# A change to a kernel

A Trainium2 kernel in raw Bass. Each change is traced through the code before it is run; then its result is given, and at the end why.

## The inputs

From the reference program:

~~~python
kernel_name = 'mk_conv_preact_d2_conv_nchw16_c7ac28'
_drawn_inputs = setup_inputs
def setup_inputs(seed: int = 0):
    np.random.seed(seed)
    _w = jnp.asarray
    def _rec_inputs():
        import jax
        import jax.numpy as jnp
        _gk = jax.random.key(seed)
        x = -0.000125 + 0.9999 * jax.random.normal(jax.random.fold_in(_gk, 1), (8, 16, 512, 512), jnp.float32)
        return x
    x = _rec_inputs()
    def _L0_conv_setup():
        import jax, jax.numpy as jnp
        import numpy as np
        from jax import lax
        K = 3
        P = 1
        _CONV_PAD = K - 1 - P
        def _rconv(a, w):
            return lax.conv_general_dilated(a, w, window_strides=(1, 1), padding=[(_CONV_PAD, _CONV_PAD), (_CONV_PAD, _CONV_PAD)], dimension_numbers=('NCHW', 'OIHW', 'NCHW'))
        key = jax.random.key(seed)
        k1, k2, k3, k4, k5 = jax.random.split(key, 5)
        N, C_IN, C_OUT, H, W = (8, 16, 16, 512, 512)
        x = jax.random.normal(k1, (N, C_IN, H, W), dtype=jnp.float32)
        scale = 1.0 / np.sqrt(C_IN * K * K)
        w_real = jax.random.normal(k2, (C_IN, C_OUT, K, K), dtype=jnp.float32) * scale
        w_imag = jax.random.normal(k3, (C_IN, C_OUT, K, K), dtype=jnp.float32) * scale
        b_real = jax.random.normal(k4, (C_OUT,), dtype=jnp.float32) * scale
        b_imag = jax.random.normal(k5, (C_OUT,), dtype=jnp.float32) * scale
        return {'x': x, 'w_real': w_real, 'w_imag': w_imag, 'b_real': b_real, 'b_imag': b_imag}
    _L0_conv_all = _L0_conv_setup()
    _L0_conv_in = {k: v for k, v in _L0_conv_all.items() if k in ('w_real', 'w_imag', 'b_real', 'b_imag', )}
    del _L0_conv_all
    def _L1_conv_setup():
        import jax, jax.numpy as jnp
        import numpy as np
        from jax import lax
        KERNEL_SIZE = 15
        def _mean_filter(x, k):
            B, C, H, W = x.shape
            pad = k // 2
            kh = jnp.ones((1, 1, k, 1), x.dtype) / k
            kw = jnp.ones((1, 1, 1, k), x.dtype) / k
            xr = x.reshape(B * C, 1, H, W)
            y = lax.conv_general_dilated(xr, kh, (1, 1), [(pad, pad), (0, 0)])
            y = lax.conv_general_dilated(y, kw, (1, 1), [(0, 0), (pad, pad)])
            return y.reshape(B, C, H, W)
        key = jax.random.key(seed)
        x = jax.random.normal(key, (8, 16, 512, 512), dtype=jnp.float32)
        return {'x': x}
    _L1_conv_all = _L1_conv_setup()
    _L1_conv_in = {k: v for k, v in _L1_conv_all.items() if k in ()}
    del _L1_conv_all
    return {
        "x": x,
        "L0_conv_w_real": _L0_conv_in["w_real"],
        "L0_conv_w_imag": _L0_conv_in["w_imag"],
        "L0_conv_b_real": _L0_conv_in["b_real"],
        "L0_conv_b_imag": _L0_conv_in["b_imag"],
    }
def setup_inputs(seed=0):
    import zlib
    import numpy as np
    out = dict(_drawn_inputs(seed))
    spreads = {}
    factors = {'L0_conv_b_real': 200.0, 'L0_conv_b_imag': 200.0}
    for name, (base, spread) in spreads.items():
        noise = np.random.default_rng([zlib.crc32(name.encode()), seed]).standard_normal(out[name].shape)
        drawn = base * np.exp(spread * noise) if base else spread * noise
        out[name] = jnp.asarray(drawn.astype(out[name].dtype))
    for name, factor in factors.items():
        out[name] = (out[name] * factor).astype(out[name].dtype)
    return out
~~~

## The kernel

This version passes the check below. Parts that the changes do not touch are left out, as marked.

~~~python
import itertools
from contextlib import ExitStack
import numpy as np
import concourse.bass as bass
from concourse import mybir
F32 = mybir.dt.float32
F16 = mybir.dt.float16
ALU = mybir.AluOpType
ACT = mybir.ActivationFunctionType
P = 128
B, C, H, W = 8, 16, 512, 512
HB = P // C
HL = HB // 2
HP = P // 2
T = H // HB
# ... lines 16 to 20 left out
R = K // 2
# ... lines 22 to 30 left out
PRIMED = 1
# ... lines 32 to 38 left out
NG = 4
# ... lines 40 to 112 left out
def build(nc, x, w_real, w_imag, b_real, b_imag, tab, bd_dram, out):
    x_v = x.rearrange("b c (s hl t) w -> b s c hl (t w)", s=2, hl=HL)
    out_v = out.rearrange("b c (s hl t) w -> b s c hl (t w)", s=2, hl=HL)
    with ExitStack() as ctx:
        def sb(name, shape, dt=F32):
            return ctx.enter_context(nc.sbuf_tensor(name, shape, dt))
        def sem(name):
            return ctx.enter_context(nc.semaphore(name))
        img = sb("img", [P, T, W])
        tb = {n: sb(n, list(tab[n].shape), tab[n].dtype) for n in TABLES if n not in IN_DRAM}
        vmat = sb("vmat", [NV, 12, NV], F16)
        cosw, sinw = tb["cosw"][:, :, QUARTER:], tb["cosw"][:, :, 0:HALF]
        arena = sb("arena", [P, 12 * W])
# ... lines 126 to 135 left out
        ob_all = sb("ob_all", [P, NS * 2 * W])
        ob = [ob_all[:, s * 2 * W:(s + 1) * 2 * W].rearrange("p (r w) -> p r w", r=2) for s in range(NS)]
        term_row = [[ob[s][:, i, :].rearrange("p (a j) -> p a j", a=2) for i in range(2)] for s in range(2)]
        q_row = [ob[2][:, s, :].rearrange("p (a j) -> p a j", a=2) for s in range(2)]
        stage = [ob_all[:, s * 3 * W:(s + 1) * 3 * W].bitcast(F16) for s in range(2)]
        assert GROUP_T * REC <= 6 * W
        vbase, vrow, vterm = q_row[0], q_row[1], term_row[0]
        hv = [sb(f"hv{l}", [NV, 2, HZ], F16) for l in range(2)]
        bd_all = sb("bd_all", [P, NG, REC], F16)
        bd = [bd_all[:, s].rearrange("p (j m) -> p j m", j=12) for s in range(NG)]
        flat_bd = bd_all[:].rearrange("p s r -> p (s r)").bitcast(F32)
        turn_mat = {n: flat_bd[:, i * P:(i + 1) * P]
                    for i, n in enumerate(("ident", "neg_ident", "neg_prev", "next_"))}
        uvw = [flat_bd[:, W + i * 12 * C:W + (i + 1) * 12 * C].rearrange("p (j c) -> p j c", j=12)
               for i in range(2)]
        wrap_mat = [sb(f"wrap_mat{s}", [P, P], F16) for s in range(NG)]
        wrap_row = sb("wrap_row", [P, W], F16)
        wrap_high = sb("wrap_high", [P, W], F16)
        block_mat = sb("block_mat", [P, 9, P])
        kappa = sb("kappa", [P, 3, T, 2])
# ... lines 156 to 161 stand in the diff
        mean_row = sb("mean_row", [P, C])
        edge = sb("edge", [P, 8])
        stat = sb("stat", [P, T, 6])
        parity_mean = stat[:, :, 1:6:3]
        sc = sb("sc", [P, 28])
        xt_ps = ctx.enter_context(nc.psum_tensor("xt_ps", [P, 8, P], F16))
        h_ps = ctx.enter_context(nc.psum_tensor("h_ps", [P, 2, W], F32))
        p0_own = [ctx.enter_context(nc.psum_tensor(f"p0_{i}", [P, W], F32)) for i in range(3)]
        p0 = [p0_own[0][:], h_ps[:, 1], p0_own[1][:], p0_own[2][:]]
        p1 = ctx.enter_context(nc.psum_tensor("p1", [P, W], F32))
        p2 = ctx.enter_context(nc.psum_tensor("p2", [P, W], F32))
        uv_ps, c_ps = p0[2], p0[3]
        c_tab = c_ps[:, P:4 * P].rearrange("p (i t a) -> p i t a", i=3, a=2)
        turned_ps = [h_ps[:, s, :].rearrange("p (k m) -> p k m", k=NQ) for s in range(2)]
        tab_in, w_in, zeroed = sem("tab_in"), sem("w_in"), sem("zeroed")
        setup_chain, setup_done = sem("setup_chain"), sem("setup_done")
        vmat_spaced, vmat_in = sem("vmat_spaced"), sem("vmat_in")
# ... lines 179 to 184 left out
        vg_done, vxt_made, vxt_kept, vh_made, vh_kept = (sem("vg_done"), sem("vxt_made"), sem("vxt_kept"),
                                                         sem("vh_made"), sem("vh_kept"))
        v_mixed, v_rows, v_stacked, v_high, v_wrap = (sem("v_mixed"), sem("v_rows"), sem("v_stacked"),
                                                      sem("v_high"), sem("v_wrap"))
        v_means, v_meant, kappa_made, c_made, c_kept = (sem("v_means"), sem("v_meant"), sem("kappa_made"),
                                                        sem("c_made"), sem("c_kept"))
        known_made = sem("known_made")
        vg_split, vh_split = sem("vg_split"), sem("vh_split")
        bd_made = sem("bd_made")
        bd_stored = [sem(f"bd_stored{s}") for s in range(2)]
        bd_in = [sem(f"bd_in{s}") for s in range(NG)]
        g_done, g_split, xt_made, xt_kept, h_made, h_kept, h_split = (
            sem("g_done"), sem("g_split"), sem("xt_made"), sem("xt_kept"), sem("h_made"), sem("h_kept"),
            sem("h_split"))
        p1_half, p2_half, p0_half = sem("p1_half"), sem("p2_half"), sem("p0_half")
        mix_step = sem("mix_step")
# ... lines 201 to 208 stand in the diff
        moved, presummed, head_ready, tail_ready = sem("moved"), sem("presummed"), sem("head_ready"), sem("tail_ready")
        head_chain, tail_chain = sem("head_chain"), sem("tail_chain")
        mats_ready, mean_made, mean_spread = sem("mats_ready"), sem("mean_made"), sem("mean_spread")
        mean_kept, bordered = sem("mean_kept"), sem("bordered")
        turned, high_done, low_done, banded = sem("turned"), sem("high_done"), sem("low_done"), sem("banded")
        row_kept = sem("row_kept")
        row_out = sem("row_out")
        stored = [sem(f"stored{s}") for s in range(NS)]
        flat = img[:, T - SCRATCH:T, :].rearrange("p t w -> p (t w)")
        raw = [flat[:, i * 144:(i + 1) * 144].rearrange("p (o a b) -> p o a b", o=C, a=3) for i in range(2)]
        vraw = [flat[:, (2 + i) * 144:(3 + i) * 144].rearrange("p (o a b) -> p o a b", o=C, a=3)
                for i in range(2)]
        aa = flat[:, 576:864].rearrange("p (r f o b) -> p r f o b", r=2, f=3, o=C)
        base = flat[:, 864:1152].rearrange("p (f j o) -> p f j o", f=3, j=6)
        spaced = flat[:, 1152:1152 + 6 * NV].rearrange("p (j m) -> p j m", j=6)
        spaced16 = flat[:, 1440:1440 + 6 * NV].bitcast(F16).rearrange("p (j m) -> p j m", j=12)
# ... lines 225 to 235 left out
        def row_matrices(engine, link, room, terms):
            scr, full = room
            for j in terms:
# ... lines 239 to 243 left out
                link(engine.tensor_tensor(full, scr, part(0), ALU.add))
                link(engine.tensor_tensor(scr, part(2), trig(1), ALU.mult))
                link(engine.tensor_tensor(full, scr, full, ALU.add))
# ... lines 247 to 250 left out
        def _(sp):
            for n in TABLES:
                if n not in IN_DRAM:
                    sp.dma_start(tb[n][:], tab[n]).then_inc(tab_in, 16)
            sp.wait_ge(zeroed, 1)
            for i, wr in enumerate((w_real, w_imag)):
                w_flat = wr.rearrange("i o a b -> i (o a b)")
                for k in range(2):
                    sp.dma_start(flat[k * HP:(k + 1) * HP, i * 144:(i + 1) * 144],
                                 w_flat.unsqueeze(1).broadcast_to([C, HL, 144])).then_inc(w_in, 16)
                for k in range(3):
                    sp.dma_start(flat[32 * k:32 * k + C, (2 + i) * 144:(3 + i) * 144], w_flat).then_inc(w_in, 16)
            for i, br in enumerate((b_real, b_imag)):
                sp.dma_start(sc[0:HP:HL, 20 + i:21 + i], br.rearrange("(c o) -> c o", o=1)).then_inc(w_in, 16)
            def load(b, k):
                for i in range(2):
                    sp.dma_start(img[i * HP:(i + 1) * HP, k * CHUNK:(k + 1) * CHUNK, :].rearrange("p t w -> p (t w)"),
                                 x_v[b, i, :, :, k * CHUNK * W:(k + 1) * CHUNK * W]).then_inc(loaded[k], 16)
            def store(b, j, s):
                sp.wait_ge(row_out, PRIMED + b * T + j * 2 + 2)
                for i in range(2):
                    sp.dma_start(out_v[b, i, :, :, j * (2 * W):(j + 1) * (2 * W)],
# ... lines 273 to 275 left out
            sp.wait_ge(vmat_spaced, 1)
            for k in range(3):
                sp.dma_start(vmat[k * C:(k + 1) * C, :, :].rearrange("p j m -> p (j m)"),
                             spaced16[32 * k:32 * k + C, :, :].rearrange("p j m -> p (j m)")).then_inc(vmat_in, 16)
            sp.wait_ge(vmat_in, 48)
            sp.wait_ge(setup_done, 1)
            for k in range(NCH - SCRATCH // CHUNK, NCH):
                load(0, k)
            for g in range(T // GROUP_T):
                sp.wait_ge(bd_made, g + 1)
                sp.dma_start(bd_dram[g * GROUP_T:(g + 1) * GROUP_T].rearrange("t p r -> p t r"),
                             stage[g % 2][:, 0:GROUP_T * REC].rearrange("p (t r) -> p t r", t=GROUP_T)
                             ).then_inc(bd_stored[g % 2], 16)
            for s in range(2):
                sp.wait_ge(bd_stored[s], 8 * (T // GROUP_T))
            sp.dma_start(tail, tab["hilbert_kernel"]).then_inc(bias_in, 16)
            def matrices(b):
                def fetch(t, s):
                    sp.dma_start(bd_all[:, s], bd_dram[t]).then_inc(bd_in[s], 16)
                    sp.dma_start(wrap_mat[s][:], tab["wrap_h16"][t]).then_inc(bd_in[s], 16)
                sp.wait_ge(uv_summed, PRIMED + (b + 1) * NCH)
                for t in range(NG):
                    fetch(t, t)
                with sp.Fori(1, T // NG) as i:
                    for s in range(NG):
                        sp.wait_ge(p0_ready, b * T + i * NG + (PRIMED + s - NG + 1))
                        fetch(i * NG + s, s)
            def refill(b, k):
                last = (k + 1) * CHUNK - 1
                if last < T - K:
                    sp.wait_ge(moved, b * NDIFF + last + 1)
                elif last <= T - R - 2:
                    sp.wait_ge(turned, b * T + last + R + 2)
                else:
                    sp.wait_ge(row_out, PRIMED + b * T + last + 1)
                load(b + 1, k)
            with sp.Fori(0, B - 1) as b:
                matrices(b)
                for j in range(T // 2):
                    store(b, j, j % NS)
                    if j == 4:
                        sp.wait_ge(turned, b * T + 1)
                        sp.dma_start(tail, tab["hilbert_kernel"]).then_inc(bias_in, 16)
                    k = (j - 5) // 2
                    if j >= 5 and j % 2 == 1 and k <= NCH - 3:
                        refill(b, k)
# ... lines 322 to 327 left out
            for s in range(NS):
                sp.wait_ge(stored[s], PRIMED + 32 * B * USES[s])
        @block.tensor
        def _(pe):
            mm = nc.tensor.matmul
            pe.wait_ge(tab_in, 16 * len(tb))
            def group_mean(n):
                pe.wait_ge(s_mean, n)
                mm(c_ps[:, 16:17], tb["group_mean"][:], sc[:, 0:1], start=True, stop=True).then_inc(s_gmean, 1)
            def group_variance(n):
                pe.wait_ge(s_dev, n)
                mm(c_ps[:, 17:18], tb["group_mean"][:], sc[:, 3:4], start=True, stop=True).then_inc(s_gvar, 1)
# ... lines 340 to 347 left out
            def hilbert(dst, cols, rows=P):
                for a in range(2):
                    for half in range(2):
                        k = 2 * (1 - a) + half
                        for i, (lx, lt) in enumerate(((0, 0), (0, 1), (1, 0))):
                            m = mm(dst(a), xT[:, 4 * lx + k, 0:rows], tb["hilbert16"][:, lt, k, 0:cols],
                                   start=(half == 0 and i == 0), stop=(half == 1 and i == 2))
                return m
            def product(dst, mat, j, parts, start, stop):
                for i, (lm, lp) in enumerate(((0, 0), (0, 1), (1, 0))):
                    m = mm(dst, mat(6 * lm + j), parts(lp), start=start and i == 0, stop=stop and i == 2)
                return m
            def edge_terms(mat, rows):
                def add(c0, c1, j, z, first, last):
                    for i, (lm, lp) in enumerate(((0, 0), (0, 1), (1, 0))):
                        m = mm(c_ps[0:rows, c0:c1], mat(6 * lm + j), z(lp), start=first and i == 0,
                               stop=last and i == 2, skip_group_check=True)
# ... lines 365 to 369 left out
                add(0, 4, 3, opp(0), True, False)
                add(2, 6, 5, opp(2), False, False)
                add(2, 4, 2, same(2), False, False)
                return add(2, 4, 4, same(4), False, True)
            def sum_row(b, k, s, r, row, start=False, stop=False):
# ... lines 375 to 378 left out
                m = mm(uv_ps[0:NV, :], w, img[:, row, :], start=start, stop=stop)
# ... lines 380 to 385 left out
            def front_turn(n, s):
                pe.wait_ge(g_split, PRIMED + n + 1)
                pe.wait_ge(xt_kept, PRIMED + n)
                turn(gp[s]).then_inc(xt_made, 1)
            def front_hilbert(n):
                pe.wait_ge(xt_kept, PRIMED + n + 1)
                pe.wait_ge(h_split, PRIMED + n)
                hilbert(lambda a: h_ps[:, 0, a * HALF:(a + 1) * HALF], HALF).then_inc(h_made, 1)
            def layer0(b):
                pe.wait_ge(s_scale, b * 2 + 1)
                mm(c_ps[0:NV, 18:20], tb["to_virtual"][:], sc[:, 8:10], start=True, stop=True).then_inc(s_vsum, 1)
                pe.wait_ge(kappa_made, b + 1)
                for i in range(3):
                    for f in range(3):
                        m = mm(c_tab[:, i], block_mat[:, 3 * i + f, :], kappa[:, f], start=(f == 0), stop=(f == 2))
# ... lines 401 to 409 left out
                pe.wait_ge(xt_kept, PRIMED + b * T + 1)
# ... lines 411 to 415 left out
                for pt, jg, jh in ((p1[:], 2, 3), (p2[:], 4, 5), (p0[0], 0, 1)):
# ... lines 417 to 421 left out
                def front(i, s, first):
                    n = b * T + i * NG + s
                    if first * NG + s + 1 < T:
                        front_hilbert(n + 1)
                    if first * NG + s + 2 < T:
                        front_turn(n + 2, (s + 2) % NG)
                def mix(i, s, first):
                    n = b * T + i * NG + s
                    def low(h, j):
                        return bd[s][h * HP:(h + 1) * HP, j, :]
                    def g_part(h, l):
                        return gp[s][h * HP:(h + 1) * HP, l, :]
                    def h_part(h, l):
                        return hp[s % 2][h * HP:(h + 1) * HP, l]
                    def half_terms(bank, j, i3, half, opens, closes):
                        lm, lp = ((0, 0), (0, 1), (1, 0))[i3]
                        for own in (True, False):
                            out_half = half if own else 1 - half
                            m = mm(bank[out_half * HP:(out_half + 1) * HP, :],
                                   low(half, 6 * lm + (j if own else j + 1)),
                                   (g_part if own else h_part)(half, lp),
                                   start=opens and i3 == 0, stop=closes and i3 == 2, skip_group_check=True)
# ... lines 444 to 487 stand in the diff
                pe.wait_ge(v_means, b + 1)
                for j in range(3):
                    m = mm(c_ps[:, 40 + 2 * j:42 + 2 * j], tb["from_virtual"][:, j, :], vmean[:], start=True, stop=True)
                m.then_inc(v_meant, 1)
                mix(0, 0, 0)
                for s in range(1, NG):
                    front(0, s, 0)
                    if s == NG - 1:
                        pe.wait_ge(known_made, b + 1)
                    mix(0, s, 0)
                with pe.Fori(1, T // NG - 1) as i:
                    for s in range(NG):
                        front(i, s, 1)
                        mix(i, s, 1)
                for s in range(NG):
                    front(T // NG - 1, s, T // NG - 1)
# ... lines 504 to 506 left out
            def layer1(b, follow):
                def turn_row(u, *terms):
                    for k in range(NQ):
                        for i, (mat, row) in enumerate(terms):
                            m = mm(turned_ps[u % 2][:, k, :], row[:, k * P:(k + 1) * P], mat,
# ... lines 512 to 526 left out
                def box_row(u):
                    pe.wait_ge(low_done, b * T + u + 1)
                    pe.wait_ge(row_out, PRIMED + b * T + u)
                    for k in range(NQ):
                        lo, hi = max(k * P - R, 0), min(k * P + P + R, W)
                        for l in range(2):
                            m = mm(p0[0][:, lo:hi], parts[u % 2][:, l, k, :],
                                   tb["band16"][:, lo - k * P + R:hi - k * P + R],
                                   start=(u == 0 and k == 0 and l == 0),
                                   stop=(u == T - 1 and k == NQ - 1 and l == 1), skip_group_check=True)
# ... lines 537 to 541 left out
                mm(c_ps[:, 24:24 + C], sc[:, 24:25].broadcast_to([P, P]), mean_in[:], start=True, stop=True).then_inc(mean_spread, 1)
# ... lines 543 to 564 left out
            with pe.Fori(0, B - 1) as b:
                layer0(b)
                layer1(b, True)
            layer0(B - 1)
            layer1(B - 1, False)
        @block.scalar
        def _(act):
            def copy(out_, in_):
                return nc.scalar.activation(out_, in_, ACT.Identity)
            def deviation(n):
                act.wait_ge(s_var, n)
                nc.scalar.activation(sc[:, 5:6], sc[:, 4:5], ACT.Sqrt).then_inc(s_sd, 1)
            act.wait_ge(setup_done, 1)
            with act.Fori(0, B) as b:
                deviation(b * 2 + 1)
                act.wait_ge(s_scale, b * 2 + 1)
                act.wait_ge(row_out, PRIMED + b * T)
                def normalise(i, s, first=1):
                    n = b * T + i * NG + s
                    if first > 0:
                        act.wait_ge(p0_ready, PRIMED + n - (NG - 1))
                    row = parity(img[:, i * NG + s, :])
                    act.wait_ge(g_split, PRIMED + n)
                    nc.scalar.activation(halves(gp[s][:, 0, :]), row, ACT.Identity, bias=sc[:, 9:10], scale=sc[:, 8:9])
                    nc.scalar.activation(halves(g32), row, ACT.Identity,
                                         bias=sc[:, 9:10], scale=sc[:, 8:9]).then_inc(g_done, 1)
                def keep_turned(n):
                    act.wait_ge(xt_made, n + 1)
                    act.wait_ge(h_made, PRIMED + n)
                    nc.scalar.activation(xT.rearrange("p k (s m) -> p k s m", s=2)[:, :, ::-1, :],
                                         xt_ps[:].rearrange("p k (s m) -> p k s m", s=2),
                                         ACT.Identity).then_inc(xt_kept, 1)
                def keep_hilbert(n, s, first=1):
                    act.wait_ge(h_made, PRIMED + n + 1)
                    if first * NG + s > 1:
                        act.wait_ge(p0_ready, PRIMED + n - 1)
                    nc.scalar.activation(hp[s % 2][:, 0], halves(h_ps[:, 0]), ACT.Identity,
                                         scale=1.0 / TAB_SCALE).then_inc(h_kept, 1)
                def add_half_row(n, t, s):
                    act.wait_ge(half_made, n + 1)
                    for a in range(2):
                        row = img[:, t, a:W:2]
                        ins = nc.scalar.activation(row, row, ACT.Identity, bias=half_row[:, s, a:a + 1])
                    ins.then_inc(x1_whole, 1)
                normalise(0, 0, 0)
                act.wait_ge(s_vscale, b + 1)
                act.wait_ge(uv_summed, PRIMED + (b + 1) * NCH)
                for dst in (halves(gp[3][0:NV, 0, :]), vbase[0:NV]):
                    ins = nc.scalar.activation(dst, parity(uv_ps[0:NV, :]), ACT.Identity,
                                               bias=sc[0:NV, 13:14], scale=sc[0:NV, 12:13])
                ins.then_inc(vg_done, 1)
                act.wait_ge(vxt_made, b + 1)
                copy(xT[:, :, 0:NV], xt_ps[:, :, 0:NV]).then_inc(vxt_kept, 1)
                normalise(0, 1, 0)
                act.wait_ge(vh_made, b + 1)
                nc.scalar.activation(hv[0][:, :, 0:HALF + NZ], h_ps[0:NV, :, 0:HALF + NZ],
# ... lines 621 to 625 left out
                def slot(i, s, first):
                    n = b * T + i * NG + s
                    t = first * NG + s
# ... lines 629 to 632 left out
                    if t + 1 < T:
                        keep_hilbert(n + 1, (s + 1) % NG, first + (s + 1) // NG)
                    if t + 2 < T:
                        keep_turned(n + 2)
                    if t == 0:
                        act.wait_ge(v_stacked, b + 1)
                        nc.scalar.activation(wrap_high[:], p0[2], ACT.Identity, scale=sc[:, 27:28]).then_inc(v_high, 1)
# ... lines 640 to 666 left out
                scaled(turn_mat["ident"], tb["ident"][:], sc[:, 10:11]).then_inc(mats_ready, 1)
                scaled(turn_mat["neg_prev"], tb["prev"][:], sc[:, 17:18]).then_inc(mats_ready, 1)
                high_part(0)
                scaled(turn_mat["next_"], tb["next_"][:], sc[:, 10:11]).then_inc(mats_ready, 1)
                scaled(turn_mat["neg_ident"], tb["ident"][:], sc[:, 17:18]).then_inc(mats_ready, 1)
                for u in range(1, T):
                    high_part(u)
                    if u <= R:
                        copy(kept_row[u - 1], img[:, u - 1, :]).then_inc(row_kept, 1)
        @block.vector
        def _(dve):
            V = nc.vector
            count = [0]
            def link(ins, s=setup_chain):
                count[0] += 1
                ins.then_inc(s, 1)
                dve.wait_ge(s, count[0])
# ... lines 684 to 689 stand in the diff
            dve.wait_ge(tab_in, 16 * len(tb))
            dve.wait_ge(w_in, 16 * (2 * (2 + 3) + 2))
            V.tensor_reduce(sc[:, 0:1], flat[:, 0:2 * 144], mybir.AxisListType.X, ALU.max,
                            apply_absolute_value=True).then_inc(max_w, 1)
            dve.wait_ge(max_all, 1)
            link(V.tensor_scalar(sc[:, 2:3], sc[:, 1:2], 1e-30, None, ALU.max))
            link(V.tensor_scalar(unscale, sc[:, 2:3], 1.0 / (MAT_SCALE * ROW_SCALE), None, ALU.mult))
            link(V.reciprocal(sc[:, 3:4], sc[:, 2:3]))
            link(V.tensor_scalar(flat[:, 0:4 * 144], flat[:, 0:4 * 144], sc[:, 3:4], MAT_SCALE, ALU.mult, ALU.mult))
            link(V.tensor_scalar(tb["cosw"][:], tb["cosw"][:], unscale, None, ALU.mult))
            link(V.tensor_scalar(sc[:, 26:27], sc[:, 3:4], MAT_SCALE * ROW_SCALE / WRAP_SCALE, None, ALU.mult))
            link(V.tensor_tensor(sc[:, 27:28], sc[:, 26:27], tb["low_rows"][:], ALU.mult))
            wr, wi = raw
            link(V.tensor_copy(aa[:, 0, 0], wr[:, :, 1]))
            link(V.tensor_copy(aa[:, 1, 0], wi[:, :, 1]))
            link(V.tensor_tensor(aa[:, 0, 1], wr[:, :, 0], wr[:, :, 2], ALU.add))
            link(V.tensor_tensor(aa[:, 1, 1], wi[:, :, 0], wi[:, :, 2], ALU.add))
# ... lines 707 to 709 left out
            def combine(dst, re, im, sr, si):
# ... lines 711 to 718 left out
                pair(2, re, ALU.add, sr)
                pair(3, im, ALU.add, -si)
# ... lines 721 to 723 left out
            dve.sem_inc(base_ready, 1)
# ... lines 725 to 738 left out
            for primed in (t1_done, t2_done, t_added, q_done, x1_done, g_split, xt_kept, h_made, h_split, p0_ready,
                           row_out, *stored):
                dve.sem_inc(primed, PRIMED)
            def count_row(b, t):
                if t % CHUNK == 0:
                    dve.wait_ge(loaded[t // CHUNK], b * 32 + 32)
                V.bn_stats(stat[:, t, :], img[:, t, :]).then_inc(rows_counted, 1)
# ... lines 746 to 762 left out
            def statistics(n, b):
# ... lines 764 to 768 left out
                V.bn_aggr(sc[:, 0:2], stat[:].rearrange("p t s -> p (t s)")).then_inc(s_mean, 1)
# ... lines 770 to 773 left out
                V.scalar_tensor_tensor(sc[:, 3:4], sc[:, 2:3], sc[:, 2:3], sc[:, 1:2],
                                       ALU.mult, ALU.add).then_inc(s_dev, 1)
                dve.wait_ge(s_gvar, n)
                V.tensor_scalar(sc[:, 4:5], c_ps[:, 17:18], EPS, None, ALU.add).then_inc(s_var, 1)
# ... lines 778 to 781 left out
                lk(V.tensor_scalar(sc[:, 11:12], sc[:, 11:12], -0.5, 1.5, ALU.mult, ALU.add))
# ... lines 783 to 792 left out
            def layer0(b):
# ... lines 794 to 800 left out
                for s in range(NS):
                    dve.wait_ge(stored[s], PRIMED + b * (32 * USES[s]))
# ... lines 803 to 809 left out
                lk(V.tensor_scalar(kappa[:, 0], parity_mean, sc[:, 8:9], sc[:, 9:10], ALU.mult, ALU.add))
# ... lines 811 to 819 left out
                lk(V.scalar_tensor_tensor(known[:], c_tab[:, 2], unscale, parity_mean, ALU.mult, ALU.add))
                V.scalar_tensor_tensor(known[:, 0, 0:1], bcol[:, 0:1], 1.0 / HALF, known[:, 0, 0:1],
                                       ALU.mult, ALU.add).then_inc(c_kept, 1)
# ... lines 823 to 826 left out
                V.tensor_tensor(img[:, 0, 0:1], img[:, 0, 0:1], bcol[:, 0:1], ALU.add).then_inc(bias_added, 1)
                dve.wait_ge(bias_added, 2 * b + 1)
                dve.wait_ge(bias_in, 16 * b + 16)
                V.scalar_tensor_tensor(img[:, 0, :], tail[:], bcol[:, 1:2], img[:, 0, :],
                                       ALU.mult, ALU.add).then_inc(bias_added, 1)
# ... lines 832 to 834 left out
                for dst, pt, cc, wave in ((t1, p1, 4, cosw), (t2, p2, 0, sinw)):
                    for a in range(2):
                        ins = V.scalar_tensor_tensor(dst[0:NV, a, :], pt[0:NV, a * HALF:(a + 1) * HALF],
                                                     edge[0:NV, cc + a:cc + a + 1], wave[0:NV, a, :],
                                                     ALU.add, ALU.mult)
                lk(ins)
                lk(V.tensor_tensor(t1[0:NV], t1[0:NV], t2[0:NV], ALU.add))
                for a in range(2):
                    ins = V.tensor_scalar(vbase[0:NV, a, :], p0[0][0:NV, a * HALF:(a + 1) * HALF],
                                          edge[0:NV, 2 + a:3 + a], unscale[0:NV], ALU.add, ALU.mult)
                lk(ins)
                V.tensor_tensor(vrow[0:NV], vbase[0:NV], t1[0:NV], ALU.add).then_inc(v_rows, 1)
                dve.wait_ge(v_rows, b + 1)
                lk(V.tensor_reduce(vmean[:], vrow[0:NV], mybir.AxisListType.X, ALU.add))
# ... lines 849 to 855 left out
                V.scalar_tensor_tensor(wrap_row[:], p0[2], sc[:, 26:27], wrap_high[:],
                                       ALU.mult, ALU.subtract).then_inc(v_wrap, 1)
# ... lines 858 to 860 left out
                for f in range(2):
                    for a in range(2):
                        ins = V.scalar_tensor_tensor(known[:, :, a], tb["trig_h"][:, f], vwrap[:, 1 + f, a:a + 1],
                                                     known[:, :, a], ALU.mult, ALU.add)
                    lk(ins)
                for a in range(2):
                    ins = V.tensor_scalar(known[:, :, a], known[:, :, a], vwrap[:, 0, a:a + 1], 0.5, ALU.add, ALU.mult)
                ins.then_inc(known_made, 1)
                dve.wait_ge(known_made, b + 1)
                def wave_terms(n, t, s, first):
                    t1, t2 = term_row[s % 2]
                    if first * NG + s > 1:
                        dve.wait_ge(t_added, PRIMED + n - 1)
                    dve.wait_ge(p1_ready, n + 1)
                    for a in range(2):
                        ins = V.scalar_tensor_tensor(t1[:, a, :], p1[:, a * HALF:(a + 1) * HALF],
                                                     bias_c[:, 1, t, 1 - a:2 - a], cosw[:, a, :],
                                                     ALU.subtract, ALU.mult)
                    ins.then_inc(t1_done, 1)
                    dve.wait_ge(p2_ready, n + 1)
                    for a in range(2):
                        ins = V.scalar_tensor_tensor(t2[:, a, :], p2[:, a * HALF:(a + 1) * HALF],
                                                     bias_c[:, 0, t, 1 - a:2 - a], sinw[:, a, :],
                                                     ALU.add, ALU.mult)
                    ins.then_inc(t2_done, 1)
                def finish_row(n, t, s, first):
                    dve.wait_ge(q_done, PRIMED + n + 1)
                    dve.wait_ge(p0_ready, PRIMED + n + 1)
                    V.scalar_tensor_tensor(parity(img[:, t, :]), halves(p0[s]), unscale, q_row[s % 2],
# ... lines 890 to 900 stand in the diff
                    if t >= 1:
                        wave_terms(n - 1, i * NG + s - 1, (s - 1) % NG, first - (s < 1))
                    if t + 1 < T:
                        low_hilbert(n + 1, (s + 1) % NG)
                    if t >= 2:
                        finish_row(n - 2, i * NG + s - 2, (s - 2) % NG, first - (s < 2))
                for s in range(NG):
                    slot(0, s, 0)
                for s in range(NG):
                    slot(1, s, 1)
                with dve.Fori(2, T // NG - 1) as i:
                    for s in range(NG):
                        slot(i, s, 2)
                for s in range(NG):
                    slot(T // NG - 1, s, T // NG - 1)
# ... lines 916 to 922 stand in the diff
                assert links[0] == LINKS, links[0]
            def layer1(b, follow):
                def low_part(u):
                    dve.wait_ge(high_done, b * T + u + 1)
                    V.tensor_tensor(parts[u % 2][:, 1], turned_ps[u % 2], parts[u % 2][:, 0],
                                    ALU.subtract).then_inc(low_done, 1)
                def border(u):
                    dve.wait_ge(turned, b * T + u + 1)
                    first, op = (0, ALU.add) if u <= R else (HP + HL - 1, ALU.subtract)
                    edge_cols = turned_ps[u % 2][:, :, first:first + HP - HL + 1:HL]
                    V.tensor_tensor(edge_cols, edge_cols, mean_row[:].unsqueeze(1).broadcast_to([P, NQ, C]),
                                    op).then_inc(bordered, 1)
                def add_box(u):
                    j = u // 2
                    if u % 2 == 0:
                        dve.wait_ge(stored[j % NS], PRIMED + 32 * (b * USES[j % NS] + j // NS))
                    dve.wait_ge(banded, b * T + u + 1)
                    V.scalar_tensor_tensor(ob[j % NS][:, u % 2, :], p0[0], 1.0 / (K * K * BOX_SCALE), img[:, u, :],
                                           ALU.mult, ALU.add).then_inc(row_out, 1)
                dve.wait_ge(presummed, b * 2 + 2)
                dve.wait_ge(s_scale, b * 2 + 2)
                V.tensor_scalar(tail, tail, sc[:, 10:11], sc[:, 23:24], ALU.mult, ALU.add).then_inc(tail_ready, 1)
# ... lines 945 to 966 left out
        def _(pool):
            G = nc.gpsimd
            pool.wait_ge(max_w, 1)
            G.partition_all_reduce(sc[:, 1:2], sc[:, 0:1], P, bass.bass_isa.ReduceOp.max).then_inc(max_all, 1)
            pool.wait_ge(tab_in, 16 * len(tb))
            def sum_weights(b, k):
                pool.wait_ge(uv_summed, PRIMED + b * NCH + max(k - 1, 0))
                rows = tb["virt_h"][:, k * CHUNK:(k + 1) * CHUNK, :].rearrange("p t j -> p (t j)")
                G.tensor_tensor(uvw[k % 2][:, :, 0:C], rows.unsqueeze(2).broadcast_to([P, 12, C]),
# ... lines 976 to 984 left out
            row_matrices(G, link, scratch_g, range(4, 6))
            pool.wait_ge(setup_done, 1)
            def layer0(b):
                def split_g(n, s):
                    pool.wait_ge(g_done, n + 1)
                    G.tensor_tensor(gp[s][:, 1, :], g32, gp[s][:, 0, :], ALU.subtract).then_inc(g_split, 1)
                def add_terms(n, t, s, first):
                    q = q_row[s % 2]
                    if first * NG + s > 1:
                        pool.wait_ge(x1_done, PRIMED + n - 1)
                    pool.wait_ge(t2_done, PRIMED + n + 1)
                    G.tensor_tensor(q, term_row[s % 2][0], term_row[s % 2][1], ALU.add).then_inc(t_added, 1)
                    pool.wait_ge(t_added, PRIMED + n + 1)
                    G.tensor_tensor(q, q, parity(img[:, t, :]), ALU.add).then_inc(q_done, 1)
                def presum(n, t):
                    total, links = (head, head_chain) if t <= R else (tail, tail_chain)
                    at_r, start = (t, 0) if t <= R else (t - (T - R), T - R)
                    pool.wait_ge(x1_whole, n + 1)
                    if at_r == 0:
                        return
                    rows = R if t <= R else R - 1
                    if at_r == 1:
                        ins = G.tensor_tensor(total, img[:, start, :], img[:, t, :], ALU.add)
                    else:
# ... lines 1009 to 1014 stand in the diff
                    if t + 3 < T:
# ... lines 1016 to 1021 stand in the diff
                pool.wait_ge(bias_added, 2 * b + 2)
                for t in range(1, 3):
                    split_g(b * T + t, t)
                for t in range(R + 5):
                    slot(t // NG, t % NG, t // NG, sum_t=t - 4 if t >= 4 else None)
                assert (R + 5) % NG == 0
                with pool.Fori((R + 5) // NG, T // NG - 1) as i:
                    for s in range(NG):
                        slot(i, s, 2)
# ... lines 1031 to 1036 stand in the diff
                def difference(u):
                    if u >= R + 3:
                        pool.wait_ge(turned, b * T + u - 1)
                    G.tensor_tensor(diff[u % 2], img[:, u + R, :], img[:, u - R - 1, :],
                                    ALU.subtract).then_inc(moved, 1)
                pool.wait_ge(s_scale, b * 2 + 2)
                for u in range(R + 1, T - R):
                    difference(u)
                    if follow and u >= LAG - 1 and (u - (LAG - 1)) % CHUNK == 0:
                        sum_weights(b + 1, (u - (LAG - 1)) // CHUNK)
                if follow:
                    for k in range((T - R - LAG) // CHUNK + 1, NCH):
                        sum_weights(b + 1, k)
            for k in range(made[0], NCH):
                sum_weights(0, k)
            with pool.Fori(0, B - 1) as b:
                layer0(b)
# ... lines 1054 to 1075 left out
~~~

## The check

Each version is built for the chip and then run in the instruction-level simulator with its race detector on. The run must end, and the outputs must be finite and agree with the reference within bounds. A version can fail by a data race, a semaphore race, a deadlock, NaN or inf, wrong values, a read of memory that it has not written, or a refusal by the build. The simulator fills memory that was never written with NaN and refuses most reads of bytes that still belong to an earlier tile. The race detector takes semaphore waits and drains, with what follows from them, as order. Queue order serves between TensorE's matmuls and transposes, except in the row-tile case below; on another engine it does not order a compute instruction's write after an earlier compute instruction's read, whatever the distance. It also counts as data races, when nothing orders them, two engines on one PSUM bank and 32-partition quadrant, reads included; two matmuls from different row tiles of one tiling mode into one bank and quadrant; and two Pool instructions in which different Q7 cores both read or both write the same 16 partitions, the cores being counted from each operand's start partition. A wait on an engine's compute instruction covers its earlier compute instructions. Most reads of SBUF or PSUM bytes last written under another tensor's name are refused, padding included.

## Change 1, to the kernel above

~~~diff
--- before.py
+++ after.py
@@ -156,6 +156,7 @@
         bias_c = sb("bias_c", [P, 2, T, 2])
         known = sb("known", [P, T, 2])
         half_row = sb("half_row", [P, NG, 2])
+        minus_half = sb("minus_half", [P, 2])
         vmean = sb("vmean", [NV, 2])
         vwrap = sb("vwrap", [P, 3, 2])
         mean_in = sb("mean_in", [P, C])
@@ -201,8 +202,9 @@
         p1_ready, p2_ready, p0_ready = sem("p1_ready"), sem("p2_ready"), sem("p0_ready")
         t1_done, t2_done, t_added, q_done, x1_done = (sem("t1_done"), sem("t2_done"), sem("t_added"), sem("q_done"),
                                                       sem("x1_done"))
-        x1_counted, half_made, x1_whole, stat_fixed = (sem("x1_counted"), sem("half_made"), sem("x1_whole"),
-                                                       sem("stat_fixed"))
+        x1_counted, half_scaled, half_made, x1_whole, stat_fixed = (sem("x1_counted"), sem("half_scaled"),
+                                                                    sem("half_made"), sem("x1_whole"),
+                                                                    sem("stat_fixed"))
         bias_in, bias_added = sem("bias_in"), sem("bias_added")
         base_ready, pool_matrices = sem("base_ready"), sem("pool_matrices")
         max_w, max_all = sem("max_w"), sem("max_all")
@@ -444,44 +446,45 @@
                         return m
                     pe.wait_ge(bd_in[s], 32 * (b * (T // NG) + i + 1))
                     pe.wait_ge(h_split, PRIMED + n + 1)
-                    pe.wait_ge(t1_done, PRIMED + n)
-                    pe.sem_inc(mix_step, 1)
-                    first_half = [(p1[:], 2)] * 3 + [(p0[s], 0)] * 3 + [(p2[:], 4)] * 3
+                    if first == 0 and s == 0:
+                        pe.wait_ge(v_wrap, b + 1)
+                    if first > 0:
+                        pe.wait_ge(x1_done, PRIMED + n - (NG - 1))
+                    mm(p0[s], wrap_mat[s][:], wrap_row[:], start=True, stop=False, skip_group_check=True)
+                    first_half = [(p0[s], 0)] * 3 + [(p2[:], 4)] * 3 + [(p1[:], 2)] * 3
                     for r in range(10):
                         if r == 1:
+                            pe.wait_ge(t1_done, PRIMED + n)
+                            pe.sem_inc(mix_step, 1)
+                        if r == 3:
                             pe.wait_ge(t2_done, PRIMED + n)
-                            pe.sem_inc(mix_step, 1)
-                        if r == 3 and first > 0:
-                            pe.wait_ge(x1_done, PRIMED + n - (NG - 1))
                             pe.sem_inc(mix_step, 1)
                         if r < 9:
                             bank, j = first_half[r]
                             if r == 6:
-                                pe.wait_ge(p2_half, n + 1)
+                                pe.wait_ge(p1_half, n + 1)
                                 pe.sem_inc(mix_step, 1)
-                            m = half_terms(bank, j, r % 3, 0, r < 6, r >= 6)
+                            m = half_terms(bank, j, r % 3, 0, 3 <= r < 6, r >= 6)
                             if r == 2:
-                                m.then_inc(p1_half, 1)
+                                m.then_inc(p0_half, 1)
                             if r == 5:
-                                m.then_inc(p0_half, 1)
+                                m.then_inc(p2_half, 1)
                             if r == 8:
-                                m.then_inc(p2_ready, 1)
+                                m.then_inc(p1_ready, 1)
                         if r >= 1:
                             bank, j = first_half[(r + 5) % 9]
                             if r == 4:
-                                pe.wait_ge(p1_half, n + 1)
+                                pe.wait_ge(p0_half, n + 1)
                                 pe.sem_inc(mix_step, 1)
                             if r == 7:
-                                pe.wait_ge(p0_half, n + 1)
+                                pe.wait_ge(p2_half, n + 1)
                                 pe.sem_inc(mix_step, 1)
                             m = half_terms(bank, j, (r - 1) % 3, 1, r <= 3, r > 3)
                             if r == 3:
-                                m.then_inc(p2_half, 1)
+                                m.then_inc(p1_half, 1)
                             if r == 6:
-                                m.then_inc(p1_ready, 1)
-                    if first == 0 and s == 0:
-                        pe.wait_ge(v_wrap, b + 1)
-                    mm(p0[s], wrap_mat[s][:], wrap_row[:], start=False, stop=True, skip_group_check=True).then_inc(p0_ready, 1)
+                                m.then_inc(p0_ready, 1)
+                    m.then_inc(p2_ready, 1)
                 front(0, 0, 0)
                 pe.wait_ge(v_rows, b + 1)
                 mm(p0[2], tb["stack_virtual"][:], vrow[0:NV, :, :], start=True, stop=True).then_inc(v_stacked, 1)
@@ -684,6 +687,7 @@
             dve.sem_inc(uv_summed, PRIMED)
             V.memset(sc[:, 0:24], 0.0)
             V.memset(sc[:, 24:25], 1.0 / HB)
+            V.memset(minus_half[:], -0.5)
             V.memset(flat[:, 0:4 * 144], 0.0)
             V.memset(spaced, 0.0).then_inc(zeroed, 1)
             dve.wait_ge(zeroed, 1)
@@ -890,11 +894,6 @@
                                            ALU.mult, ALU.add).then_inc(x1_done, 1)
                     dve.wait_ge(x1_done, PRIMED + n + 1)
                     V.bn_stats(stat[:, t, :], img[:, t, :]).then_inc(x1_counted, 1)
-                    if first * NG + s >= NG:
-                        dve.wait_ge(x1_whole, n - (NG - 1))
-                    dve.wait_ge(x1_counted, n + 1)
-                    V.scalar_tensor_tensor(half_row[:, s, :], stat[:, t, 1:6:3], -0.5, known[:, t, :],
-                                           ALU.mult, ALU.add).then_inc(half_made, 1)
                 def slot(i, s, first):
                     n = b * T + i * NG + s
                     t = first * NG + s
@@ -916,7 +915,8 @@
                 wave_terms(b * T + T - 1, T - 1, (T - 1) % NG, T // NG)
                 for t in (T - 2, T - 1):
                     finish_row(b * T + t, t, t % NG, T // NG)
-                dve.wait_ge(half_made, (b + 1) * T)
+                dve.wait_ge(x1_counted, (b + 1) * T)
+                dve.wait_ge(half_scaled, (b + 1) * T)
                 V.scalar_tensor_tensor(parity_mean, parity_mean, 0.5, known[:], ALU.mult, ALU.add).then_inc(stat_fixed, 1)
                 dve.wait_ge(stat_fixed, b + 1)
                 statistics(b * 2 + 2, b)
@@ -1009,6 +1009,14 @@
                         pool.wait_ge(links, b * (rows - 1) + at_r - 1)
                         ins = G.tensor_tensor(total, total, img[:, t, :], ALU.add)
                     ins.then_inc(links if at_r < rows else presummed, 1)
+                def mean_half(n, t, s, first):
+                    if first * NG + s >= NG:
+                        pool.wait_ge(x1_whole, n - (NG - 1))
+                    pool.wait_ge(x1_counted, n + 1)
+                    G.tensor_tensor(half_row[:, s, :], stat[:, t, 1:6:3], minus_half[:], ALU.mult).then_inc(half_scaled, 1)
+                    pool.wait_ge(half_scaled, n + 1)
+                    G.tensor_tensor(half_row[:, s, :], half_row[:, s, :], known[:, t, :],
+                                    ALU.add).then_inc(half_made, 1)
                 def slot(i, s, first, sum_t=None):
                     n = b * T + i * NG + s
                     t = first * NG + s
@@ -1016,6 +1024,8 @@
                         split_g(n + 3, (s + 3) % NG)
                     if t >= 1:
                         add_terms(n - 1, i * NG + s - 1, (s - 1) % NG, first - (s < 1))
+                    if t >= 3:
+                        mean_half(n - 3, i * NG + s - 3, (s + 1) % NG, first - (s < 3))
                     if sum_t is not None:
                         presum(b * T + sum_t, sum_t)
                 split_g(b * T, 0)
@@ -1031,6 +1041,8 @@
                 for t in range(T - NG, T):
                     slot(t // NG, t % NG, t // NG, sum_t=t - 4 if t - 4 >= T - R else None)
                 add_terms(b * T + T - 1, T - 1, (T - 1) % NG, T // NG)
+                for t in range(T - 3, T):
+                    mean_half(b * T + t, t, t % NG, T // NG)
                 for t in range(T - 4, T):
                     presum(b * T + t, t)
             def layer1(b, follow):
~~~

### Trace

1. The diff, hunk by hunk.
 - New SBUF tensor `minus_half` [P, 2] F32 (8 bytes per partition).
 - New semaphore `half_scaled`.
 - PE `mix`: the `wrap_mat[s]` matmul into `p0[s]` moves from last to first and becomes the opener (`start=True`). The bank order becomes p0, p2, p1 for half 0 and p1, p0, p2 for half 1. Waits on `v_wrap`, `x1_done`, `t1_done`, `t2_done` and the three `*_half` semaphores move. `p0_ready` moves to r == 6, `p1_ready` to r == 8, `p2_ready` to the last matmul.
 - DVE setup: memset of `minus_half`.
 - DVE `finish_row`: the `half_row` op and its waits on `x1_whole` and `x1_counted` go.
 - DVE tail: the wait on `half_made` becomes waits on `x1_counted` and `half_scaled`.
 - Pool: `mean_half` makes `half_row` in two tensor_tensor ops, called at slot t for row t-3 and three times at the end.

2. `minus_half`: who writes it before Pool reads it? DVE does, before `V.memset(spaced, 0.0).then_inc(zeroed, 1)` and `dve.wait_ge(zeroed, 1)`; Pool reads only after `pool.wait_ge(setup_done, 1)`. Both operands of the new Pool ops are in SBUF, so the Trainium skill's ban on GPSIMD touching PSUM is not met. This closes.

3. `mean_half`: is each Pool access ordered? `stat[:, t]` is written by bn_stats, which increments `x1_counted`, and Pool waits `n + 1`. The first op increments `half_scaled`, waited before the second reads it. Slot `s` is reused after `x1_whole >= n - 3`, which covers ACT's read for row n-4. `known` was made before the slots, and the `finish_row` chain follows it. DVE overwrites `parity_mean` only after `half_scaled >= (b+1)*T`, so all Pool reads of `stat` are over. Closed.

4. Could the Pool order deadlock? In slot t, row t-3 needs `x1_counted` from `finish_row(t-3)`, in DVE slot t-1. That needs `add_terms(t-3)`, done in Pool slot t-2. `presum(t-4)` then needs `add_half_row(t-4)`, fed by `mean_half` in slot t-1. At the end, rows T-3 to T-1 precede `presum(T-4..T-1)`. No cycle shows; where ACT calls `add_half_row` is left out.

5. `mix`, accumulation. Half 0: r = 0..2 p0, 3..5 p2, 6..8 p1. Half 1 uses `(r + 5) % 9`: r = 1..3 gives entries 6..8 (p1), r = 4..6 gives 0..2 (p0), r = 7..9 gives 3..5 (p2).
 - p0: opened by the wrap matmul over all 128 partitions, added to by half 0, closed by half 1 at r = 6.
 - p2: half 0 opens at r = 3 (`3 <= r < 6`), half 1 closes at r = 9.
 - p1: half 1 opens at r = 1, half 0 closes at r = 8.
 Each opener's own and crossed matmul together cover both 64-partition output halves, so bits and data start fresh everywhere. The sums are right.

6. Two row tiles in one bank? p0 half 1 at r = 4 waits `p0_half`, raised at r = 2; p1 half 0 at r = 6 waits `p1_half`, raised at r = 3; p2 half 1 at r = 7 waits `p2_half`, raised at r = 5. Within each r the two halves use different banks. Closed.

7. Banks against readers. p1 is first written at r = 1 after `t1_done >= PRIMED + n` (row n-1 read); p2 at r = 3 after `t2_done`; p0[s] after `x1_done >= PRIMED + n - 3`, which is row n-4. For the first four rows: p0[0] was read for `vbase` before `v_rows`; p0[1] is `h_ps[:, 1]`, free after `vh_split`; p0[2] is free after `v_wrap`, now waited in mix(0,0); p0[3] is `c_ps`, guarded by `known_made` before mix(0,3). `v_wrap` depends on `v_stacked`, issued before mix(0,0), and on ACT's slot 0, fed by front(0,0), so the earlier wait does not hang. Closed.

8. What else relied on `p0_ready`? It was raised by the last matmul of a mix, so it stood for the end of every read of `bd[s]`, `gp[s]` and `hp[s % 2]`. It now fires at r = 6, and five `half_terms` calls follow: half 0 into p1 at r = 7 and 8, half 1 into p2 at r = 7, 8 and 9. Each call issues two matmuls, so ten matmuls lie past the signal.

9. `hp`: does `keep_hilbert(n)` overwrite row n-2's operand early? It waits `p0_ready` for row n-2, but also `h_made >= PRIMED + n + 1`. That increment comes from `front_hilbert(n)`, in the front of row n-1, issued on PE after the whole of mix(n-2). The Trainium skill states that MATMULs complete in program order, so this hazard is covered.

10. `bd`: does the fetch have a second wait like that? SP runs `sp.wait_ge(p0_ready, b * T + i * NG + (PRIMED + s - NG + 1))`, then `fetch(i * NG + s, s)`, which writes all of `bd_all[:, s]`. For b = 0, i = 1, s = 0 the value is 4 + (1 + 0 - 4 + 1) = 2: the initial 1 plus row 0's increment. That comes from r = 6 of mix(0,0).
 Still to read `bd[0]` then are, for example, r = 8 half 0: `low(0, 8)` and `low(0, 9)`, and r = 9 half 1: `low(1, 10)` and `low(1, 11)`, all inside `bd_all[:, 0]`. The printed fetch code waits on nothing else between that wait and the DMA. The DMA write and the PE reads are therefore unordered.
 A middle trip (b = 0, i = 8, s = 2) waits for 32 + 0 = 32, row 30's r = 6 signal, with the same gap. The last trip (i = T/NG - 1, s = 3) waits for row T-5 the same way. It happens at every fetch beyond the first four of each batch.

11. `wrap_mat[s]` in the same fetch is safe: its matmul is now first and is covered by `p0_ready`.

12. `gp[s]`: `normalise` waits `p0_ready` for row n-4 and `g_split` for row n-1, then ACT writes `gp[s][:, 0]`. Row n-4 still reads `gp[s]` at r = 7 to 9. The call's place in ACT's slot is left out, so any extra order is unknown; it is a likely second instance.

13. Forecast. Arithmetic, bank order and the Pool move hold. The early `p0_ready` releases `bd[s]` to SP's DMA while PE still has ten matmuls reading it, on every schedule in the sense of order by semaphores. A data race on `bd_all[:, s]`, at the first refetch in batch 0, is expected, with `gp` a probable companion.

Verdict before the run: it fails with a data race (chance of passing: 4 in 100).

### Result

The version failed with a data race.

~~~text
RaceCondition: Single-core race (core 0)
WRITE(bd_all) without proper synchronization with prior op READ(bd_all) which is PE instruction #208, but this WRITE is only synchronized with PE instructions through #207. The current op is SDMA packets on HWDGE queue of SP (qSPDynamicHW) engines 0,1,2,3,4,5,6,7,8,9,10,11,12,13,14,15 (#90 on engine 0).
Prior Instruction I-1354 :  PE Matmult out=[dt.float32@p1_set:[[512, 64], [1, 512]]] in=[dt.float16@arena_set+1536:[[12288, 64], [1, 512]], dt.float16@bd_all_set+128:[[3072, 64], [1, 64]]] start_tensor_calc=False stop_tensor_calc=False tile_size=(64, 64) tile_position=(0, 0) 
Current Instruction I-194 :  SP DMACopy out=[dt.float16@bd_all_set:[[3072, 128], [1, 768]], R64[SP_bcreg0_lo:SP_bcreg0_hi]] in=[dt.float16@bd_dram_set:R[SP_tmp_192][[768, 128], [1, 768]], R64[SP_bcreg0_lo:SP_bcreg0_hi]] queue=qSPDynamicHW mode=Copy oob_is_err=True cce_op=AluOpType.bypass single_packet=False ant_dge_precooked=True  update:S[bd_in0]+=16
~~~

## Trying a fix

Step 10: PE #207 is the r == 6 matmul raising `p0_ready`; #208, reading `bd_all` at +128 (`low(0, 2)`) into p1, is r == 7's first. Both `fetch` and step 12's `normalise` need the mix's last matmul, which `p2_ready`, unprimed, marks without delaying DVE's `p0_ready`.

~~~diff
--- before.py
+++ after.py
@@ -301,5 +301,5 @@
                 with sp.Fori(1, T // NG) as i:
                     for s in range(NG):
-                        sp.wait_ge(p0_ready, b * T + i * NG + (PRIMED + s - NG + 1))
+                        sp.wait_ge(p2_ready, b * T + i * NG + (s - NG + 1))
                         fetch(i * NG + s, s)
             def refill(b, k):
@@ -586,5 +586,5 @@
                     n = b * T + i * NG + s
                     if first > 0:
-                        act.wait_ge(p0_ready, PRIMED + n - (NG - 1))
+                        act.wait_ge(p2_ready, n - (NG - 1))
                     row = parity(img[:, i * NG + s, :])
                     act.wait_ge(g_split, PRIMED + n)
~~~

For b = 0, i = 1, s = 0 the fetch waits for 1, the end of row 0's mix; `normalise` for row n waits for n - 3, the end of row n-4. Both then follow every read of the slot. The ten extra matmuls wait on nothing from SP or ACT, so no cycle is added. `keep_hilbert` stays covered by `h_made`. The main risk is a hidden fault around ACT's left-out calls of `add_half_row`, now fed by Pool. Chance of passing: 85 in 100.

The patched version passed the check.

The run confirms that no race is left in the simulator with both waits on `p2_ready`; the patched version was not run on a chip. The patch cures the fault and keeps the new bank order and the Pool move. It holds a refetch or a `normalise` until the end of the mix that reads the slot. The copy into `wrap_mat[s]` waits longer than it must, since its matmul now comes first. The `normalise` hunk was not tested alone, and its need rests partly on left-out lines. `keep_hilbert` needed no edit.

## Why change 1 failed

Before the change the last matmul of a mix, the `wrap_mat[s]` product, raised `p0_ready`, so SP's wait on it also covered every read of `bd[s]`. The rule is the check's own: semaphore waits and drains, with what follows from them, give the order, and a wait on an engine's compute instruction covers its earlier compute instructions, not those that follow.

A chip could be harmed: the Trainium skill calls unsynchronised access by independent engines a real hazard, so matmuls could take another row's matrices (not run).

The trace in hindsight. The forecast was right. Steps 8 and 10 decided it, and both hold when recounted, as do row 30 for the middle trip and row T-5 for the last.

Step 12 rested on left-out lines of ACT's `slot`; the message does not name `gp`, so that race is likely but not reported, and the patched version waits on `p2_ready` there. Step 9's cover for `hp` agrees with the pass, since `keep_hilbert` still waits on `p0_ready`. Step 4 left ACT's call of `add_half_row` open, and step 2 leans on an unprinted increment of `setup_done`. The patched version keeps the Pool move and the new bank order, which settles those doubts for the simulator.

To carry over. When a reordering leaves a semaphore increment ahead of instructions that it used to cover, list every wait on that semaphore and check which buffers each one frees, not only the bank it is named after.
